# A change to a kernel

A Trainium2 kernel in raw Bass. Each change is traced through the code before it is run; then its result is given, and at the end why.

## The inputs

The reference program's inputs, by name, type and shape:

~~~text
L0_attn_x: float32 [2, 1024, 256]
L0_attn_W_in: float32 [1344, 256]
L0_attn_conv_w: float32 [768, 4]
L0_attn_dt_bias: float32 [64]
L0_attn_A_log: float32 [64]
L0_attn_D: float32 [64]
L0_attn_norm_w: float32 [512]
L0_attn_W_out: float32 [256, 512]
L0_ffn_w_gate: float32 [256, 8]
L0_ffn_w_gate_up: float32 [8, 256, 256]
L0_ffn_w_down: float32 [8, 128, 256]
L0_ffn_w_sh_gate_up: float32 [256, 1024]
L0_ffn_w_sh_down: float32 [512, 256]
L1_attn_w_qkv: float32 [768, 256]
L1_attn_b_qkv: float32 [768]
L1_attn_w_out: float32 [256, 256]
L1_attn_b_out: float32 [256]
L1_ffn_w1: float32 [1024, 256]
L1_ffn_b1: float32 [1024]
L1_ffn_w2: float32 [256, 1024]
L1_ffn_b2: float32 [256]
L2_attn_ln_scale: float32 [256]
L2_attn_ln_bias: float32 [256]
L2_attn_mix_k: float32 [256]
L2_attn_mix_v: float32 [256]
L2_attn_mix_r: float32 [256]
L2_attn_time_first: float32 [256]
L2_attn_time_decay: float32 [256]
L2_attn_Wk: float32 [256, 256]
L2_attn_Wv: float32 [256, 256]
L2_attn_Wr: float32 [256, 256]
L2_attn_Wo: float32 [256, 256]
L2_ffn_wq_gate: int32 [704, 256]
L2_ffn_s_gate: float32 [704]
L2_ffn_wq_up: int32 [704, 256]
L2_ffn_s_up: float32 [704]
L2_ffn_wq_down: int32 [256, 704]
L2_ffn_s_down: float32 [256]
L3_attn_ln1_g: float32 [256]
L3_attn_ln1_b: float32 [256]
L3_attn_ln2_g: float32 [256]
L3_attn_ln2_b: float32 [256]
L3_attn_tm_g: float32 [256]
L3_attn_tm_b: float32 [256]
L3_attn_time_decay: float32 [256]
L3_attn_time_first: float32 [256]
L3_attn_Wk: float32 [256, 256]
L3_attn_Wv: float32 [256, 256]
L3_attn_Wr: float32 [256, 256]
L3_attn_Wo: float32 [256, 256]
L3_attn_bo: float32 [256]
L3_attn_cm_g: float32 [256]
L3_attn_cm_b: float32 [256]
L3_attn_Wck: float32 [256, 1024]
L3_attn_Wcv: float32 [1024, 256]
L3_attn_Wcr: float32 [256, 256]
L3_ffn_router_weight: float32 [8, 256]
L3_ffn_router_bias: float32 [8]
L3_ffn_gate_up_proj: float32 [8, 256, 512]
L3_ffn_gate_up_proj_bias: float32 [8, 512]
L3_ffn_down_proj: float32 [8, 256, 256]
L3_ffn_down_proj_bias: float32 [8, 256]
~~~

## The kernel

This version passes the check below. Parts that the changes do not touch are left out, as marked.

~~~python
from contextlib import ExitStack
import concourse.bass as bass
from concourse import mybir
from concourse.alu_op_type import AluOpType as ALU
F32 = mybir.dt.float32
BF16 = mybir.dt.bfloat16
I32 = mybir.dt.int32
U32 = mybir.dt.uint32
ACT = mybir.ActivationFunctionType
AX = mybir.AxisListType
P = 128
BATCH, SEQ, DIM = 2, 1024, 256
TOKENS = BATCH * SEQ
TILES = TOKENS // P
GROUP = 512
GT = GROUP // P
HALVES = SEQ // GROUP
DK = DIM // P
HID, HEADS, HEAD_P, STATE, CONV_K = 512, 64, 8, 128, 4
# ... lines 20 to 22 left out
N_EXP = 8
SHARED = 4
L0_UNITS = SHARED + N_EXP
COLS = [("conv_w", CONV_BLK * CONV_K), ("D", Z_BLK), ("norm_w", Z_BLK), ("b_qkv", 6), ("b1", 8),
# ... lines 27 to 34 left out
    at, found = 0, {}
# ... lines 36 to 41 left out
L0_ROW_AT, N_L0_ROWS = offsets(L0_ROWS)
# ... lines 43 to 47 left out
class Event:
    def __init__(self, sem, per, credit=0, base=0):
        self.sem, self.per, self.credit, self.base = sem, per, credit, base
    def grant(self, eng):
        eng.sem_inc(self.sem, self.credit)
    def done(self, trip, n=None):
        n = self.per - 1 if n is None else n
        return self.base + self.credit + trip * self.per + n + 1
    def room(self, trip, n=0):
        return self.base + trip * self.per + n + 1
# ... lines 58 to 63 left out
    def wait_filled(self, eng, trip, n):
        eng.wait_ge(self.filled.sem, self.filled.done(trip, n))
# ... lines 66 to 70 left out
def layer0(nc, mem, ctx, io):
    sb, ps, sem = mem.scoped(ctx, "l0")
    BLK = 32
    NB = P // BLK
    PIECES, PH = 4, HEADS // 4
    x, ident, ones = mem.x, mem.ident, mem.ones
    col, row = mem.col, mem.l0_row
    w = mem.l0
    before = sb("before", [P, 1, P])
    after = sb("after", [P, P])
    lower = mem.lower
    exp_a = sb("exp_a", [P, HEADS])
    stats = sb("stats", [P, TILES, 6])
    moments = sb("moments", [P, TILES, 2])
    rstd = sb("rstd", [P, TILES])
    xn = sb("xn", [P, GT, DIM])
    xnT = sb("xnT", [P, DK, GROUP])
# ... lines 88 to 105 left out
    xp = sb("xp", [P, HEADS, 32])
# ... lines 107 to 121 left out
    flat = e[:, :, :, :].rearrange("p a h i -> p (a h i)")
# ... lines 123 to 139 left out
    y_b = Bank(sem, "l0_y_bank", 1 + NCH)
    tok_b = Bank(sem, "l0_tok_bank", 1 + 2 * NCH)
# ... lines 142 to 149 stand in the diff
    pre_ready = Event(sem("l0_pre_ready"), CONV_BLK)
    z_ready = Event(sem("l0_z_ready"), Z_BLK)
# ... lines 152 to 179 left out
    expa_ready = Event(sem("l0_expa_ready"), 1)
# ... lines 181 to 194 left out
    SOFT_AT = 1
    SUMS_AT = 4
# ... lines 197 to 202 stand in the diff
            sp.wait_ge(lc_out, 16 * (g + 1))
            for c in range(NCH):
                n = g * NCH + c
                if n > 0:
                    sp.wait_ge(e_ready.sem, e_ready.done(0, n * PIECES - 1))
                for q in range(NB):
                    rows = lc_d[g, c].rearrange("(q n) -> q n", q=NB)[q:q + 1, :].broadcast_to([BLK, BLK * HEADS])
# ... lines 210 to 216 stand in the diff
        sp.dma_start(l1.w2, io["w2T"].rearrange("(k p) n -> p k n", p=P)).then_inc(l1.sem, 16)
    @block.tensor
    def _(pe):
        def mm(out, lhsT, rhs, start=True, stop=True, **kw):
            return nc.tensor.matmul(out, lhsT, rhs, start=start, stop=stop, **kw)
        def down(g, n):
            u, tiles = down_job(n)
# ... lines 224 to 241 left out
        pe.wait_ge(mem.const_ready, mem.n_const)
        pe.wait_ge(mask_ready.sem, 1)
        with pe.Fori(0, BATCH) as b:
            with pe.Fori(0, HALVES) as half:
                g = b * HALVES + half
                pe.wait_ge(xn_ready.sem, xn_ready.done(g))
                for k, bk in ((0, gate_b), (1, up_b)):
                    bk.wait_room(pe, g, 0)
                    for t in range(GT):
                        last = nc.tensor.transpose(bank[4 + k][:, t * P:(t + 1) * P],
                                                   xn[:, t, k * P:(k + 1) * P], ident[:, :])
# ... lines 253 to 259 stand in the diff
                    for k in range(DK):
                        xt = xnT[:, k, t * P:(t + 1) * P]
                        mm(bank[7][:, 8 * t:8 * t + 8], xt, w.router[:, k, :], k == 0, k == DK - 1)
# ... lines 263 to 275 left out
                pe.wait_ge(w.ffn_sem, 16 * 4)
                for u in range(L0_UNITS):
                    if u >= SHARED:
                        down(g, u - SHARED)
                    if u == SUMS_AT:
# ... lines 281 to 292 left out
                        mm(bank[1][:, 0:256], ones[:, 0:P], a_all).then_inc(off_b.filled.sem, 1)
# ... lines 294 to 306 left out
                def b_and_cb(c):
# ... lines 308 to 311 left out
                    for q in range(NB):
                        part = slice(c * P + q * BLK, c * P + (q + 1) * BLK)
# ... lines 314 to 371 left out
    def _(act):
        act.wait_ge(mem.l0_row_ready, 16)
        nc.scalar.activation(exp_a[:, :], row("A_log"), ACT.Exp).then_inc(expa_ready.sem, 1)
        with act.Fori(0, BATCH) as b:
            with act.Fori(0, HALVES) as half:
# ... lines 377 to 440 left out
                def exps(c, k):
                    n = c * PIECES + k
                    part = bc[:, :, k * PH:(k + 1) * PH]
# ... lines 444 to 455 left out
                for c in range(NCH):
# ... lines 457 to 466 left out
                        place(c + 1)
                        exps(c + 1, PIECES - 1)
# ... lines 469 to 474 stand in the diff
        nc.gpsimd.memset(until[:, :, :], 1.0)
        nc.gpsimd.memset(older[:, :, :], 1.0)
        pool.drain()
        nc.gpsimd.affine_select(out=before[:, 0, :], in_=before[:, 0, :], compare_op=ALU.is_ge, fill=0.0,
                                base=0, pattern=[[1, P]], channel_multiplier=-1)
        nc.gpsimd.affine_select(out=after[:, :], in_=after[:, :], compare_op=ALU.is_gt, fill=0.0,
                                base=0, pattern=[[-1, P]], channel_multiplier=1)
        nc.gpsimd.affine_select(out=within[:, :, :], in_=within[:, :, :], compare_op=ALU.is_ge, fill=0.0,
                                base=0, pattern=[[BLK, NB], [1, BLK]], channel_multiplier=-1)
        nc.gpsimd.affine_select(out=until[:, :, :], in_=until[:, :, :], compare_op=ALU.is_gt, fill=0.0,
                                base=0, pattern=[[0, NB - 1], [-1, P]], channel_multiplier=1)
        nc.gpsimd.affine_select(out=older[:, :, :], in_=older[:, :, :], compare_op=ALU.is_gt, fill=0.0,
                                base=0, pattern=[[BLK, NB], [0, BLK]], channel_multiplier=-1)
        pool.drain()
        nc.gpsimd.affine_select(out=within[:, :, :], in_=within[:, :, :], compare_op=ALU.is_ge, fill=0.0,
                                base=0, pattern=[[-BLK, NB], [0, BLK]], channel_multiplier=1)
# ... lines 491 to 498 stand in the diff
            nc.gpsimd.tensor_scalar(w.out[:, k, :], w.out[:, k, :], col("norm_w", k), None, ALU.mult)
        pool.drain().then_inc(wn_ready.sem, 1)
        with pool.Fori(0, BATCH) as b:
            with pool.Fori(0, HALVES) as half:
                g = b * HALVES + half
                def out_scale(c):
                    pool.wait_ge(ssq_ready.sem, ssq_ready.done(g, c))
                    nc.gpsimd.tensor_tensor(yr[:, 1:2], yr[:, 0:1], mem.neg_half[:, 0:1], ALU.pow).then_inc(
                        yr_ready.sem, 1)
                def differences(c):
                    pool.wait_ge(bc_landed, 16 * NB * (g * NCH + c + 1))
                    for k in range(PIECES):
                        heads = slice(k * PH, (k + 1) * PH)
                        nc.gpsimd.tensor_tensor(bc[:, :, heads], bc[:, :, heads], spread(lc[:, c, heads], 1, BLK),
                                                ALU.subtract).then_inc(dd_ready.sem, 1)
# ... lines 514 to 541 left out
    def _(dve):
        def down_add(g, n):
            u, tiles = down_job(n)
# ... lines 545 to 562 left out
                                           op0=ALU.mult, op1=ALU.add).then_inc(misc_b.freed.sem, 1)
        for bk in (gate_b, up_b, yd_b, off_b, y_b, tok_b, down_b, misc_b):
# ... lines 565 to 597 stand in the diff
                                                   rstd[:, bass.ds(at, 1)], ALU.subtract, ALU.mult)
                last.then_inc(xn_ready.sem, 1)
# ... lines 600 to 765 left out
    def wait_filled(self, eng, trip, job):
        b, n = self.place[job]
        eng.wait_ge(self.filled[b].sem, self.filled[b].done(trip, n))
    def free(self, last, job):
        last.then_inc(self.freed[self.place[job][0]].sem, 1)
HB_TILES = SEQ // P
FFN_BLK = 8
BIT_EPS = 1e-8
def layer1(nc, mem, ctx, io):
    sb, ps, sem = mem.scoped(ctx, "l1")
    x, ident, ones, col, row, w = mem.x, mem.ident, mem.ones, mem.col, mem.row, mem.l1
    stats = sb("stats", [P, TILES, 6])
    moments = sb("moments", [P, TILES, 2])
    rstd = sb("rstd", [P, TILES])
    xn = sb("xn", [P, GT, DIM])
    xnT = sb("xnT", [P, DK, SEQ])
# ... lines 782 to 795 left out
    thr = sb("thr", [P, 2, 2])
    below = pT[:, :, :, :].rearrange("p s a n -> p (s a n)")
    banks = ps("l1_banks", [P, 8, GROUP])
    order = []
    at = 0
    for hf in range(HALVES):
# ... lines 802 to 810 left out
    for qt in range(HB_TILES):
        if qt + 1 < HB_TILES:
            order += score_jobs(qt + 1)
        order += [(("t", qt, i), 4 + i) for i in range(2)]
        if qt > 0:
# ... lines 816 to 823 stand in the diff
    bias_added = Event(sem("l1_bias_added"), HALVES)
    q_ready = Event(sem("l1_q_ready"), DK * HALVES)
    v_ready = Event(sem("l1_v_ready"), 2 * HALVES)
    h_ready = Event(sem("l1_h_ready"), FFN_BLK * HALVES)
    nmax_ready = Event(sem("l1_nmax_ready"), HB_TILES)
    prob_ready = Event(sem("l1_prob_ready"), HB_TILES)
    pT_dve = Event(sem("l1_pT_dve"), HB_TILES)
    pT_act = Event(sem("l1_pT_act"), HB_TILES)
    products = sem("l1_products")
    folded = sem("l1_folded")
    weight_sum = sem("l1_weight_sum")
    weight_mean = sem("l1_weight_mean")
    ternary = sem("l1_ternary")
    block = ctx.enter_context(nc.Block())
    @block.sync
    def _(sp):
        mem.load_l2(sp, io)
    @block.tensor
    def _(pe):
# ... lines 843 to 851 left out
        pe.wait_ge(mem.col_ready, 16)
        for m in range(DK):
            for o in range(DK):
                mm(banks[:, 3, m:m + 1], w.qkv[:, DK + o, m * P:(m + 1) * P], col("b_qkv", o), o == 0, o == DK - 1)
        for o in range(DK):
            last = mm(banks[:, 4, 0:DIM], col("b_qkv", 2 * DK + o).broadcast_to([P, P]), w.out[:, o, :],
                      o == 0, o == DK - 1)
        last.then_inc(products, 1)
# ... lines 860 to 866 stand in the diff
                pe.wait_ge(xn_ready.sem, xn_ready.done(b, hf))
# ... lines 868 to 870 left out
                        last = nc.tensor.transpose(jobs.bank(("xnT", hf, k))[:, t * P:(t + 1) * P],
                                                   xn[:, t, k * P:(k + 1) * P], ident[:, :])
# ... lines 873 to 881 left out
                for t in range(GT // 2):
                    jobs.wait_room(pe, b, ("v", hf, t))
                    for i in range(2):
                        for k in range(DK):
                            at = at0 + (2 * t + i) * P
# ... lines 887 to 892 stand in the diff
                        last = mm(jobs.bank(("f", hf, f)), w.w1[:, k, f * P:(f + 1) * P],
# ... lines 894 to 937 left out
    def _(act):
        act.wait_ge(w.sem, 16 * 4)
        for i, part in enumerate((w.w1, w.w2)):
# ... lines 941 to 944 left out
        with act.Fori(0, BATCH) as b:
# ... lines 946 to 948 left out
                nc.scalar.activation(xnT[:, 1, half], jobs.bank(("xnT", hf, 1)), ACT.Copy).then_inc(xnT_act.sem, 1)
# ... lines 950 to 980 left out
                    turn(qt - 1)
# ... lines 982 to 989 stand in the diff
        pool.wait_ge(folded, 1)
        nc.gpsimd.tensor_tensor(bias_row[:, :], bias_row[:, :], v_bias[:, :], ALU.add)
        pool.drain()
        with pool.Fori(0, BATCH) as b:
            for hf in range(HALVES):
                pool.wait_ge(xn_ready.sem, xn_ready.done(b, hf))
                xg = x[:, bass.ds(b * HB_TILES + hf * GT, GT), :]
                nc.gpsimd.tensor_tensor(xg, xg, spread(bias_row[:, :], 1, GT), ALU.add).then_inc(bias_added.sem, 1)
        w2 = mem.l2
        pool.wait_ge(w2.sem, 16 * 8)
        for part in (w2.gate, w2.up):
            nc.gpsimd.tensor_scalar(part, part.bitcast(I32), ZERO_POINT, None, ALU.subtract)
        downs = [w2.down[0:rows, lo:hi, :] for lo, hi, rows in (
            (0, Q_BLK - 1, P), (Q_BLK - 1, Q_BLK, q_rows(Q_BLK - 1)))]
        for d in downs:
            nc.gpsimd.tensor_scalar(d, d.bitcast(I32), ZERO_POINT, None, ALU.subtract)
        pool.drain()
        for d in downs:
            nc.gpsimd.tensor_tensor(d, d, spread(row("s_down"), 1, d.shape[1])[0:d.shape[0]], ALU.mult)
# ... lines 1009 to 1063 stand in the diff
                    xt = x[:, bass.ds(t0 + 2 * t, 2), :]
                    last = nc.vector.tensor_tensor(xt, xt, jobs.bank(("d", hf, t)).rearrange(
# ... lines 1066 to 1103 left out
def layer2(nc, mem, ctx, io):
    sb, ps, sem = mem.scoped(ctx, "l2")
    x, ident, ones, col, row, w = mem.x, mem.ident, mem.ones, mem.col, mem.row, mem.l2
    stats = sb("stats", [P, TILES, 6])
    moments = sb("moments", [P, TILES, 2])
    rstd = sb("rstd", [P, TILES])
    moments2 = sb("moments2", [P, GT, 2])
    rstd2 = sb("rstd2", [P, GT])
    xn = sb("xn", [P, GT, DIM])
    xnT = sb("xnT", [P, DK, GROUP])
    x2T = sb("x2T", [P, DK, 1 + GROUP])
    keep = sb("keep", [P, 3, DK])
    part = sb("part", [P, DK, GROUP])
# ... lines 1117 to 1134 left out
    ORDER = ["xnT", 0, 1, "x2T", 2, "k", "v", "r", 3, 4, 5, "down", "o"]
    names = []
    for part_ in ORDER:
        if isinstance(part_, int):
            names += [("g", part_), ("u", part_)]
# ... lines 1140 to 1147 stand in the diff
    xT_dve = Event(sem("l2_xT_dve"), 2)
    xT_act = Event(sem("l2_xT_act"), 2)
# ... lines 1150 to 1159 left out
    block = ctx.enter_context(nc.Block())
    @block.sync
    def _(sp):
        mem.load_l3a(sp, io)
        mem.load_l3b(sp, io)
        sp.wait_ge(mem.zeros_ready, 1)
        sp.dma_start(mem.slots_in.rearrange("(n p) d -> p n d", p=P),
                     spread(mem.zeros[:, :], 1, MOE_TILES)).then_inc(mem.cleared, 16)
    @block.tensor
    def _(pe):
# ... lines 1170 to 1179 left out
        with pe.Fori(0, BATCH) as b:
            with pe.Fori(0, HALVES) as half:
# ... lines 1182 to 1198 left out
                pe.wait_ge(xn_ready.sem, xn_ready.done(g, 0))
# ... lines 1200 to 1204 left out
                pe.wait_ge(xn_ready.sem, xn_ready.done(g, 1))
# ... lines 1206 to 1213 left out
                for t in range(GT // 2):
                    jobs.wait_room(pe, g, ("down", t))
# ... lines 1216 to 1232 left out
    def _(act):
        act.wait_ge(mem.col_ready, 16)
        nc.scalar.activation(wdec[:, :], mem.cols[:, COL_AT["time_decay"]:COL_AT["time_decay"] + DK],
                             ACT.Exp).then_inc(decay_exp, 1)
        with act.Fori(0, BATCH) as b:
            with act.Fori(0, HALVES) as half:
                g = b * HALVES + half
                def silu(u):
                    rows = q_rows(u)
                    jobs.wait_filled(act, g, ("g", u))
                    act.wait_ge(h_ready.sem, h_ready.room(g, u))
                    nc.scalar.activation(sg[0:rows, u % 2, :], jobs.bank(("g", u))[0:rows, :], ACT.Silu,
                                         scale=col("s_gate", u)[0:rows, :]).then_inc(silu_ready.sem, 1)
                    jobs.free(act.drain(), ("g", u))
                jobs.wait_filled(act, g, ("xnT", 1))
                nc.scalar.activation(xnT[:, 1, :], jobs.bank(("xnT", 1)), ACT.Copy).then_inc(xT_act.sem, 1)
                jobs.free(act.drain(), ("xnT", 1))
                silu(0)
                silu(1)
                jobs.wait_filled(act, g, ("x2T", 1))
                act.wait_ge(reset_done.sem, reset_done.done(b))
                nc.scalar.activation(x2T[:, 1, 1:], jobs.bank(("x2T", 1)), ACT.Identity, bias=col("ln_bias", 1),
                                     scale=col("ln_scale", 1)).then_inc(xT_act.sem, 1)
                jobs.free(act.drain(), ("x2T", 1))
                silu(2)
                for name, dst in (("k", kk), ("v", vv)):
                    for n in range(DK):
                        jobs.wait_filled(act, g, (name, n))
                        nc.scalar.activation(dst[:, n, :], jobs.bank((name, n)), ACT.Copy).then_inc(kvr_ready.sem, 1)
                        jobs.free(act.drain(), (name, n))
                for n in range(DK):
                    jobs.wait_filled(act, g, ("r", n))
                    nc.scalar.activation(rr[:, n, :], jobs.bank(("r", n)), ACT.Sigmoid).then_inc(kvr_ready.sem, 1)
                    jobs.free(act.drain(), ("r", n))
                for n, buf in enumerate((c1, c2, e2, e1)):
                    act.wait_ge(arg_ready.sem, arg_ready.done(g, n))
                    nc.scalar.activation(buf[:, :, :], buf[:, :, :], ACT.Exp).then_inc(exp_ready.sem, 1)
                for u in range(3, Q_BLK):
                    silu(u)
# ... lines 1272 to 1279 stand in the diff
                pool.wait_ge(moments2_ready.sem, moments2_ready.done(g))
                nc.gpsimd.tensor_tensor(rstd2[:, :], moments2[:, :, 1], mem.neg_half[:, 0:GT], ALU.pow).then_inc(
                    rstd2_ready.sem, 1)
                xg = x[:, bass.ds(g * GT, GT), :]
                nc.gpsimd.tensor_tensor(xg, xg, xn[:, :, :], ALU.add).then_inc(skip_added.sem, 1)
    @block.vector
    def _(dve):
# ... lines 1287 to 1304 stand in the diff
        with dve.Fori(0, BATCH) as b:
            nc.vector.memset(x2T[:, :, 0:1], 0.0)
# ... lines 1307 to 1310 left out
            with dve.Fori(0, HALVES) as half:
# ... lines 1312 to 1320 left out
                def add(name):
                    for t in range(GT // 2):
                        jobs.wait_filled(dve, g, (name, t))
                        xt = x[:, bass.ds(g * GT + 2 * t, 2), :]
                        last = nc.vector.tensor_tensor(xt, xt, jobs.bank((name, t)).rearrange(
# ... lines 1326 to 1331 stand in the diff
                                                   rstd[:, bass.ds(at, 1)], ALU.subtract, ALU.mult)
                last.then_inc(xn_ready.sem, 1)
                dve.drain()
                for t in range(GT):
                    nc.vector.bn_stats(stats[:, t, :], xn[:, t, :])
# ... lines 1337 to 1343 left out
                nc.vector.tensor_copy(xnT[:, 0, :], jobs.bank(("xnT", 0))).then_inc(xT_dve.sem, 1)
# ... lines 1345 to 1349 left out
                last.then_inc(xn_ready.sem, 1)
# ... lines 1351 to 1381 left out
                nc.vector.tensor_tensor(c2[:, :, :], kk[:, :, :], pmax[:, :, 1:], ALU.subtract).then_inc(
# ... lines 1383 to 1391 left out
                nc.vector.tensor_tensor(e1[:, :, :], pmax[:, :, 0:GROUP], q[:, :, :], ALU.subtract).then_inc(
# ... lines 1393 to 1445 left out
def layer3(nc, mem, ctx, io, out):
    sb, ps, sem = mem.scoped(ctx, "l3")
    x, ident, ones, col, row, w = mem.x, mem.ident, mem.ones, mem.col, mem.row, mem.l3
    stats = sb("stats", [P, GT, 6])
    moments = sb("moments", [P, GT, 2])
    rstd = sb("rstd", [P, GT])
    xn = sb("xn", [P, TILES, DIM])
    tmp = sb("tmp", [P, GT, DIM])
    xnT = sb("xnT", [P, DK, GROUP])
# ... lines 1455 to 1500 left out
    flat = xnT[:, :, :].rearrange("p a n -> p (a n)").rearrange("p (a d) -> p a d", d=DIM)
# ... lines 1502 to 1543 left out
        elif step == "vc":
            names += [("vc", n, t) for t in range(GT // 2)]
# ... lines 1546 to 1553 stand in the diff
    turns = [(step, n) for step, n in PLAN if step in ("turn_x", "turn_l", "turn_c")]
    turned_at = {step: i for i, step in enumerate(turns)}
# ... lines 1556 to 1574 left out
    added = Event(sem("l3_added"), TILES)
    out_written = sem("out_written")
    vmix_ready = Event(sem("l3_vmix_ready"), BATCH)
    u_row_ready = Event(sem("l3_u_row_ready"), BATCH)
# ... lines 1579 to 1582 left out
    block = ctx.enter_context(nc.Block())
    @block.sync
    def _(sp):
        sp.dma_start(bias_f[:, :], io["l3_bias"]).then_inc(bias_moved, 16)
        sp.wait_ge(bias_split, 1)
        for i in range(3):
            sp.dma_start(bias_d[i, 0:n_gu].rearrange("(p c) -> p c", p=P), bias_p[:, i, 0:32]).then_inc(bias_moved, 16)
            sp.dma_start(bias_d[i, n_gu:].rearrange("(p c) -> p c", p=P), bias_p[:, i, 32:48]).then_inc(bias_moved, 16)
        sp.wait_ge(bias_moved, 16 * 7)
        sp.dma_start(gu_bias[:, :, :].rearrange("a e n -> a (e n)"), bias_d[:, 0:n_gu]).then_inc(bias_moved, 16)
        sp.dma_start(dn_bias[:, :, :].rearrange("a e n -> a (e n)"), bias_d[:, n_gu:]).then_inc(bias_moved, 16)
        def load(i):
            sp.dma_start(xg[i % 3], mem.slots_in[i * P:(i + 1) * P, :]).then_inc(xg_landed[i % 3], 16)
        sp.wait_ge(scattered, 16 * TOP_K * TILES)
        for i in range(3):
            load(i)
        for i in range(MOE_TILES + 2):
            if i + 3 < MOE_TILES:
                jobs.wait_filled(sp, 0, ("tx", i))
                load(i + 3)
            if i >= 2:
                n = i - 2
                sp.wait_ge(oe_ready.sem, oe_ready.done(0, n))
                sp.dma_start(mem.slots_out[n * P:(n + 1) * P, :], oe[n % 2]).then_inc(oe_out[n % 2], 16)
        out_d = out.rearrange("(g t p) d -> g p t d", p=P, t=GT)
        for g in range(GROUPS):
            sp.wait_ge(added.sem, added.done(0, (g + 1) * GT - 1))
            sp.dma_start(out_d[g], x[:, g * GT:(g + 1) * GT, :]).then_inc(out_written, 16)
        sp.wait_ge(out_written, 16 * GROUPS)
    @block.tensor
    def _(pe):
# ... lines 1614 to 1756 left out
            nc.scalar.activation(xnT[:, 1, :], jobs.bank(("xnT", g, 1)), ACT.Copy).then_inc(turned_act.sem, 1)
# ... lines 1758 to 1918 left out
            nc.vector.tensor_copy(xnT[:, 0, :], jobs.bank(("xnT", g, 0))).then_inc(turned_dve.sem, 1)
# ... lines 1920 to 2141 left out
        self.region, self.at = region, 0
    def __call__(self, blocks, width):
        part = self.region[:, self.at:self.at + blocks * width]
        self.at += blocks * width
        return part.rearrange("p (a b) -> p a b", a=blocks)
class Memory(Named):
    def __init__(self, nc, ctx):
        self.nc, self.ctx = nc, ctx
    def scoped(self, ctx, prefix):
        nc = self.nc
        def sb(name, shape, dt=F32):
            return ctx.enter_context(nc.sbuf_tensor(f"{prefix}_{name}", shape, dt))
        def ps(name, shape, dt=F32):
            return ctx.enter_context(nc.psum_tensor(name, shape, dt))
        def sem(name):
            return self.ctx.enter_context(nc.semaphore(name))
        return sb, ps, sem
    def after_l0(self):
        sb, _, sem = self.scoped(self.ctx, "mid")
# ... lines 2161 to 2170 left out
        w.down = take(Q_BLK, DIM)
        w.sem = sem("w_l2")
# ... lines 2173 to 2176 left out
        w.sem, w.loads = sem("w_l3"), 9
        take = Taker(self.region_a)
        w.gate_up = take(N_EXP * DK, 2 * I_BLK * P)
        w.down = take(N_EXP * I_BLK, DIM)
        w.router = take(DK, N_EXP)
# ... lines 2182 to 2186 left out
    def load_l2(self, sp, io):
        w = self.l2
        sp.dma_start(self.rows[:, :], io["rows"].broadcast_to([P, N_ROWS])).then_inc(self.row_ready, 16)
        for part, name in ((w.gate, "wq_gateT"), (w.up, "wq_upT")):
            sp.dma_start(part.bitcast(I32), io[name].rearrange("(k p) n -> p k n", p=P)).then_inc(w.sem, 16)
        full = (Q_BLK - 1) * P
        down = w.down.bitcast(I32)
        sp.dma_start(down[:, 0:Q_BLK - 1, :], io["wq_downT"][0:full, :].rearrange("(k p) n -> p k n", p=P)).then_inc(
            w.sem, 16)
        sp.dma_start(down[0:QH - full, Q_BLK - 1, :], io["wq_downT"][full:QH, :]).then_inc(w.sem, 16)
        for part, name in ((w.k, "l2_Wk"), (w.v, "l2_Wv"), (w.r, "l2_Wr"), (w.o, "l2_Wo")):
            sp.dma_start(part, io[name].rearrange("(k p) n -> p k n", p=P)).then_inc(w.sem, 16)
    def load_l3a(self, sp, io):
        w = self.l3
        for part, name in ((w.gate_up, "l3_gate_up"), (w.down, "l3_down"), (w.router, "l3_router")):
            sp.dma_start(part, io[name].rearrange("(k p) n -> p k n", p=P)).then_inc(w.sem, 16)
    def load_l3b(self, sp, io):
        w = self.l3
        for part, name in ((w.v, "l3_Wv"), (w.r, "l3_Wr"), (w.o, "l3_Wo"), (w.cr, "l3_Wcr"), (w.ck, "l3_Wck"),
                           (w.cv, "l3_Wcv")):
            sp.dma_start(part, io[name].rearrange("(k p) n -> p k n", p=P)).then_inc(w.sem, 16)
    def col(self, name, n=0):
        at = COL_AT[name] + n
        return self.cols[:, at:at + 1]
    def l0_row(self, name):
        at = L0_ROW_AT[name]
        return self.l0_rows[:, at:at + dict(L0_ROWS)[name]]
# ... lines 2214 to 2220 stand in the diff
    mem.ones = sb("ones", [P, P])
    mem.neg_half = sb("neg_half", [P, TILES])
    mem.lower = sb("lower", [P, N_EXP, N_EXP])
    mem.cols = sb("cols", [P, N_COLS])
    mem.l0_rows = sb("l0_rows", [P, N_L0_ROWS])
    mem.x_ready, mem.col_ready = sem("x_ready"), sem("col_ready")
    mem.l0_row_ready, mem.row_ready = sem("l0_row_ready"), sem("row_ready")
    mem.moments_ready, mem.rstd_ready = sem("moments_ready"), sem("rstd_ready")
    mem.const_ready, mem.n_const = sem("const_ready"), 1
    mem.region_a = sb("region_a", [P, 13088])
    mem.region_b = sb("region_b", [P, 6144])
    w = mem.l0 = Named()
    take = Taker(mem.region_a)
    w.win = take(DK, D_IN)
    w.router = take(DK, N_EXP)
    w.gate_up = take(N_EXP * DK, 256)
    w.sh_gate_up = take(DK, 1024)
    w.down = take(L0_UNITS, DIM)
    w.out = take(Z_BLK, DIM)
    take = Taker(mem.region_b)
    l1 = mem.l1 = Named()
    l1.qkv = take(3 * DK, DIM)
    l1.out = take(DK, DIM)
    mem.l0_e = take(4, 512).rearrange("p a (h i) -> p a h i", h=16)
    mem.l0_bc = take(32, HEADS)
    l1.w1 = mem.region_a[:, 0:DK * FFN_BLK * P].rearrange("p (a b) -> p a b", a=DK)
    at = DK * (D_IN + N_EXP)
    l1.w2 = mem.region_a[:, at:at + FFN_BLK * DIM].rearrange("p (a b) -> p a b", a=FFN_BLK)
    l1.sem = sem("w_l1")
    w.in_sem, w.gate_sem, w.ffn_sem, w.out_sem = sem("w_in"), sem("w_gate"), sem("w_ffn"), sem("w_out")
    def gu(u, k, i):
        if u >= SHARED:
            return w.gate_up[:, (u - SHARED) * DK + k, i * P:(i + 1) * P]
# ... lines 2254 to 2294 stand in the diff
        for layer in (layer1, layer2):
            with ExitStack() as ctx:
                layer(nc, mem, ctx, io)
        with ExitStack() as ctx:
            layer3(nc, mem, ctx, io, out)
def lay_out(v):
# ... lines 2301 to 2323 left out
    cols = np.ascontiguousarray(np.concatenate([parts[n] for n, _ in COLS], axis=1))
# ... lines 2325 to 2328 left out
    gate_up = v["L3_ffn_gate_up_proj"]
# ... lines 2330 to 2348 left out
def kernel(**inputs):
# ... lines 2350 to 2354 left out
    io = {n: nc.dram_tensor(n, a.shape, mybir.dt.from_np(a.dtype), kind="ExternalInput").ap()
# ... lines 2356 to 2360 left out
~~~

## The check

Each version is built for the chip and then run in the instruction-level simulator with its race detector on. The run must end, and the outputs must be finite and agree with the reference within bounds. A version can fail by a data race, a semaphore race, a deadlock, NaN or inf, wrong values, a read of memory that it has not written, or a refusal by the build. The simulator fills memory that was never written with NaN and refuses most reads of bytes that still belong to an earlier tile. The race detector takes semaphore waits and drains, with what follows from them, as order. Queue order serves between TensorE's matmuls and transposes, except in the row-tile case below; on another engine it does not order a compute instruction's write after an earlier compute instruction's read, whatever the distance. It also counts as data races, when nothing orders them, two engines on one PSUM bank and 32-partition quadrant, reads included; two matmuls from different row tiles of one tiling mode into one bank and quadrant; and two Pool instructions in which different Q7 cores both read or both write the same 16 partitions, the cores being counted from each operand's start partition. A wait on an engine's compute instruction covers its earlier compute instructions. Most reads of SBUF or PSUM bytes last written under another tensor's name are refused, padding included.

## Change 1, to the kernel above

~~~diff
--- before.py
+++ after.py
@@ -142,8 +142,8 @@
     EARLY = 2 * SHARED
     down_b = Bank(sem, "l0_down_bank", EARLY + (LATE + 2) // SPREAD)
     misc_b = Bank(sem, "l0_misc_bank", 2 + 2 * NCH)
-    moments_ready = Event(mem.moments_ready, 1, base=0)
-    rstd_ready = Event(mem.rstd_ready, 1, base=0)
+    moments_ready = Event(mem.moments_ready, TILES // GT, base=0 * (TILES // GT))
+    rstd_ready = Event(mem.rstd_ready, TILES // GT, base=0 * (TILES // GT))
     xn_ready = Event(sem("l0_xn_ready"), 1)
     xnT_dve = Event(sem("l0_xnT_dve"), 1)
     xnT_act = Event(sem("l0_xnT_act"), 1)
@@ -197,6 +197,23 @@
     block = ctx.enter_context(nc.Block())
     @block.sync
     def _(sp):
+        x_d = io["x"].rearrange("(g t p) d -> g p t d", p=P, t=GT)
+        sp.dma_start(x[:, 0:GT, :], x_d[0]).then_inc(w.gate_sem, 16)
+        sp.dma_start(w.router, io["w_gate"].rearrange("(k p) n -> p k n", p=P)).then_inc(w.gate_sem, 16)
+        for g in range(1, TILES // GT):
+            sp.dma_start(x[:, g * GT:(g + 1) * GT, :], x_d[g]).then_inc(mem.x_ready, 16)
+        sp.dma_start(w.win, io["W_inT"].rearrange("(k p) n -> p k n", p=P)).then_inc(w.in_sem, 16)
+        sp.dma_start(mem.l0_rows[:, :], io["l0_rows"].broadcast_to([P, N_L0_ROWS])).then_inc(mem.l0_row_ready, 16)
+        sp.dma_start(mem.cols[:, :], io["cols"]).then_inc(mem.col_ready, 16)
+        sp.dma_start(w.sh_gate_up, io["w_sh_gate_up"].rearrange("(k p) n -> p k n", p=P)).then_inc(w.ffn_sem, 16)
+        sp.dma_start(w.gate_up,
+                     io["w_gate_up"].rearrange("(ek p) f -> p ek f", p=P)).then_inc(w.ffn_sem, 16)
+        sp.dma_start(w.down[:, 0:SHARED, :], io["w_sh_down"].rearrange("(e p) n -> p e n", p=P)).then_inc(w.ffn_sem, 16)
+        sp.dma_start(w.down[:, SHARED:, :], io["w_down"].rearrange("(e p) n -> p e n", p=P)).then_inc(w.ffn_sem, 16)
+        sp.dma_start(w.out, io["W_outT"].rearrange("(k p) n -> p k n", p=P)).then_inc(w.out_sem, 16)
+        l1 = mem.l1
+        sp.dma_start(l1.qkv, io["w_qkv"].rearrange("(k p) n -> p k n", p=P)).then_inc(l1.sem, 16)
+        sp.dma_start(l1.out, io["w_attn_outT"].rearrange("(k p) n -> p k n", p=P)).then_inc(l1.sem, 16)
         for g in range(TOKENS // GROUP):
             sp.wait_ge(lc_ready.sem, lc_ready.done(g))
             sp.dma_start(lc_d[g].rearrange("c (p h) -> p c h", p=P), lc[:, :, :]).then_inc(lc_out, 16)
@@ -210,7 +227,6 @@
                     sp.dma_start(bc[q * BLK:(q + 1) * BLK, :, :].rearrange("p i h -> p (i h)"), rows).then_inc(
                         bc_landed, 16)
         last = TOKENS // GROUP - 1
-        l1 = mem.l1
         sp.wait_ge(up_b.filled.sem, up_b.filled.done(last, 5))
         sp.dma_start(l1.w1, io["w1T"].rearrange("(k p) n -> p k n", p=P)).then_inc(l1.sem, 16)
         sp.wait_ge(up_b.filled.sem, up_b.filled.done(last, WIDE - 1))
@@ -253,7 +269,7 @@
                     last.then_inc(bk.filled.sem, 1)
                 pe.wait_ge(xnT_dve.sem, xnT_dve.done(g))
                 pe.wait_ge(xnT_act.sem, xnT_act.done(g))
-                pe.wait_ge(w.gate_sem, 16)
+                pe.wait_ge(w.gate_sem, 32)
                 pe.wait_ge(w.in_sem, 16)
                 misc_b.wait_room(pe, g, 0)
                 for t in range(GT):
@@ -469,6 +485,16 @@
                     square(c)
     @block.gpsimd
     def _(pool):
+        nc.gpsimd.memset(mem.neg_half[:, :], -0.5)
+        nc.gpsimd.memset(mem.lower[:, :, :], 1.0)
+        nc.gpsimd.memset(mem.ones[:, :], 1.0)
+        nc.gpsimd.memset(mem.ident[:, :], 0.0)
+        pool.drain()
+        nc.gpsimd.affine_select(out=mem.ident[:, :], in_=mem.ident[:, :], compare_op=ALU.not_equal, fill=1.0,
+                                base=0, pattern=[[-1, P]], channel_multiplier=1)
+        nc.gpsimd.affine_select(out=mem.lower[:, :, :], in_=mem.lower[:, :, :], compare_op=ALU.is_gt, fill=0.0,
+                                base=0, pattern=[[1, N_EXP], [-1, N_EXP]], channel_multiplier=0)
+        pool.drain().then_inc(mem.const_ready, 1)
         nc.gpsimd.memset(before[:, :, :], 1.0)
         nc.gpsimd.memset(after[:, :], 1.0)
         nc.gpsimd.memset(within[:, :, :], 1.0)
@@ -491,8 +517,11 @@
         nc.gpsimd.affine_select(out=until[:, :, :], in_=until[:, :, :], compare_op=ALU.is_gt, fill=0.0,
                                 base=BLK, pattern=[[BLK, NB - 1], [0, P]], channel_multiplier=-1)
         pool.drain().then_inc(mask_ready.sem, 1)
-        pool.wait_ge(moments_ready.sem, moments_ready.done(0))
-        nc.gpsimd.tensor_tensor(rstd[:, :], moments[:, :, 1], mem.neg_half[:, :], ALU.pow).then_inc(rstd_ready.sem, 1)
+        for n in range(TILES // GT):
+            pool.wait_ge(moments_ready.sem, moments_ready.done(0, n))
+            tiles = slice(n * GT, (n + 1) * GT)
+            nc.gpsimd.tensor_tensor(rstd[:, tiles], moments[:, tiles, 1], mem.neg_half[:, tiles], ALU.pow).then_inc(
+                rstd_ready.sem, 1)
         pool.wait_ge(mem.col_ready, 16)
         pool.wait_ge(w.out_sem, 16)
         for k in range(Z_BLK):
@@ -565,33 +594,37 @@
             bk.freed.grant(dve)
         for ev in (conv_ready, hid_ready, group_done, state_ready, strip_done):
             ev.grant(dve)
-        dve.wait_ge(mem.col_ready, 16)
+        nc.vector.memset(xp[:, :, :], 0.0)
+        dve.wait_ge(w.gate_sem, 32)
+        for n in range(TILES // GT):
+            if n == 1:
+                dve.wait_ge(mem.x_ready, 16 * (TILES // GT - 1))
+            for t in range(n * GT, (n + 1) * GT):
+                nc.vector.bn_stats(stats[:, t, :], x[:, t, :])
+            dve.drain()
+            for t in range(n * GT, (n + 1) * GT):
+                nc.vector.bn_aggr(moments[:, t, :], stats[:, t, :])
+            dve.drain()
+            tiles = slice(n * GT, (n + 1) * GT)
+            nc.vector.tensor_scalar(moments[:, tiles, 1], moments[:, tiles, 1], 1e-5, None, ALU.add).then_inc(
+                moments_ready.sem, 1)
         dve.wait_ge(mem.const_ready, mem.n_const)
         dve.wait_ge(mask_ready.sem, 1)
-        dve.wait_ge(expa_ready.sem, 1)
-        dve.wait_ge(mem.l0_row_ready, 16)
         for q in range(NB):
             rows = slice(q * BLK, (q + 1) * BLK)
             nc.vector.tensor_copy(diag[rows, :], before[rows, 0, rows])
             nc.vector.tensor_copy(turn[:, q, :].rearrange("p (s e) -> p s e", s=4),
                                   ident[:, :].rearrange("p (s r e) -> p s r e", s=4, r=NB)[:, :, q, :])
-        dve.wait_ge(mem.x_ready, 16 * (TILES // GT))
-        for t in range(TILES):
-            nc.vector.bn_stats(stats[:, t, :], x[:, t, :])
-        dve.drain()
-        for t in range(TILES):
-            nc.vector.bn_aggr(moments[:, t, :], stats[:, t, :])
-        dve.drain()
-        nc.vector.tensor_scalar(moments[:, :, 1], moments[:, :, 1], 1e-5, None, ALU.add).then_inc(
-            moments_ready.sem, 1)
-        nc.vector.memset(xp[:, :, :], 0.0)
-        dve.wait_ge(rstd_ready.sem, rstd_ready.done(0))
+        dve.wait_ge(mem.col_ready, 16)
+        dve.wait_ge(expa_ready.sem, 1)
+        dve.wait_ge(mem.l0_row_ready, 16)
         with dve.Fori(0, BATCH) as b:
             nc.vector.memset(pre[:, :, 0:CONV_K - 1], 0.0)
             nc.vector.memset(st[:, :], 0.0)
             dve.drain().then_inc(reset_done.sem, 1)
             with dve.Fori(0, HALVES) as half:
                 g = b * HALVES + half
+                dve.wait_ge(rstd_ready.sem, rstd_ready.done(0, g))
                 for t in range(GT):
                     at = g * GT + t
                     last = nc.vector.tensor_scalar(xn[:, t, :], x[:, at, :], moments[:, at, 0:1],
@@ -816,8 +849,8 @@
             order.append((("o", qt - 1), 6 + (qt - 1) % 2))
     order.append((("o", HB_TILES - 1), 6 + (HB_TILES - 1) % 2))
     jobs = Jobs(mem, banks, BATCH, order)
-    moments_ready = Event(mem.moments_ready, 1, base=1)
-    rstd_ready = Event(mem.rstd_ready, 1, base=1)
+    moments_ready = Event(mem.moments_ready, TILES // GT, base=1 * (TILES // GT))
+    rstd_ready = Event(mem.rstd_ready, TILES // GT, base=1 * (TILES // GT))
     xn_ready = Event(sem("l1_xn_ready"), HALVES)
     xnT_dve = Event(sem("l1_xnT_dve"), HALVES)
     xnT_act = Event(sem("l1_xnT_act"), HALVES)
@@ -860,7 +893,6 @@
         pe.wait_ge(weight_sum, 1)
         mm(banks[:, 0, 0:2], ones[:, :], wabs[:, :]).then_inc(weight_mean, 1)
         pe.wait_ge(folded, 1)
-        pe.wait_ge(ternary, 1)
         with pe.Fori(0, BATCH) as b:
             for hf in range(HALVES):
                 at0 = hf * GROUP
@@ -887,6 +919,7 @@
                             last = mm(jobs.bank(("v", hf, t))[:, i * DIM:(i + 1) * DIM], xnT[:, k, at:at + P],
                                       w_vo[:, k, :], k == 0, k == DK - 1)
                     jobs.fill(last, ("v", hf, t))
+                pe.wait_ge(ternary, 1)
                 for f in range(FFN_BLK):
                     jobs.wait_room(pe, b, ("f", hf, f))
                     for k in range(DK):
@@ -982,8 +1015,11 @@
             turn(HB_TILES - 1)
     @block.gpsimd
     def _(pool):
-        pool.wait_ge(moments_ready.sem, moments_ready.done(0))
-        nc.gpsimd.tensor_tensor(rstd[:, :], moments[:, :, 1], mem.neg_half[:, :], ALU.pow).then_inc(rstd_ready.sem, 1)
+        for n in range(TILES // GT):
+            pool.wait_ge(moments_ready.sem, moments_ready.done(0, n))
+            tiles = slice(n * GT, (n + 1) * GT)
+            nc.gpsimd.tensor_tensor(rstd[:, tiles], moments[:, tiles, 1], mem.neg_half[:, tiles], ALU.pow).then_inc(
+                rstd_ready.sem, 1)
         pool.wait_ge(mem.row_ready, 16)
         nc.gpsimd.tensor_tensor(bias_row[:, :], row("b_out"), row("b2"), ALU.add)
         pool.drain()
@@ -1009,55 +1045,68 @@
     @block.vector
     def _(dve):
         jobs.grant(dve)
-        for t in range(TILES):
-            nc.vector.bn_stats(stats[:, t, :], x[:, t, :])
-        dve.drain()
-        for t in range(TILES):
-            nc.vector.bn_aggr(moments[:, t, :], stats[:, t, :])
-        dve.drain()
-        nc.vector.tensor_scalar(moments[:, :, 1], moments[:, :, 1], 1e-5, None, ALU.add).then_inc(
-            moments_ready.sem, 1)
+        def statistics(n):
+            for t in range(n * GT, (n + 1) * GT):
+                nc.vector.bn_stats(stats[:, t, :], x[:, t, :])
+            dve.drain()
+            for t in range(n * GT, (n + 1) * GT):
+                nc.vector.bn_aggr(moments[:, t, :], stats[:, t, :])
+            dve.drain()
+            tiles = slice(n * GT, (n + 1) * GT)
+            nc.vector.tensor_scalar(moments[:, tiles, 1], moments[:, tiles, 1], 1e-5, None, ALU.add).then_inc(
+                moments_ready.sem, 1)
+        def norm(b, hf):
+            t0 = b * HB_TILES + hf * GT
+            dve.wait_ge(rstd_ready.sem, rstd_ready.done(0, b * HALVES + hf))
+            for t in range(GT):
+                at = t0 + t
+                last = nc.vector.tensor_scalar(xn[:, t, :], x[:, at, :], moments[:, at, 0:1],
+                                               rstd[:, at:at + 1], ALU.subtract, ALU.mult)
+            last.then_inc(xn_ready.sem, 1)
+        statistics(0)
+        statistics(1)
+        norm(0, 0)
         dve.wait_ge(products, 1)
         nc.vector.tensor_copy(w_qk[:, :, :].rearrange("p k n -> p (k n)"), banks[:, 1, :])
         nc.vector.tensor_copy(w_vo[:, :, :].rearrange("p k n -> p (k n)"), banks[:, 2, :])
         nc.vector.tensor_copy(q_bias[:, :], banks[:, 3, 0:DK])
         nc.vector.tensor_copy(v_bias[:, :], banks[:, 4, 0:DIM])
-        dve.drain().then_inc(folded, 1)
         dve.wait_ge(weight_mean, 1)
         n_w = DIM * FFN_BLK * P
         nc.vector.tensor_scalar(thr[:, 0, :], banks[:, 0, 0:2], 1.0 / n_w, BIT_EPS, ALU.mult, ALU.max)
-        dve.drain()
-        nc.vector.tensor_scalar(thr[:, 1, :], thr[:, 0, :], -0.5, None, ALU.mult)
-        dve.drain()
-        nc.vector.tensor_scalar(thr[:, 0, :], thr[:, 0, :], 0.5, None, ALU.mult)
-        dve.drain()
-        for i, part in enumerate((w.w1, w.w2)):
-            flat = part.rearrange("p a n -> p (a n)")
-            nc.vector.tensor_scalar(below[:, :], flat, thr[:, 1, i:i + 1], None, ALU.is_lt)
-            dve.drain()
-            nc.vector.scalar_tensor_tensor(out=flat, in0=flat, scalar=thr[:, 0, i:i + 1], in1=below[:, :],
-                                           op0=ALU.is_gt, op1=ALU.subtract)
-            dve.drain()
-        dve.drain().then_inc(ternary, 1)
-        dve.wait_ge(mem.row_ready, 16)
-        dve.wait_ge(rstd_ready.sem, rstd_ready.done(0))
-        with dve.Fori(0, BATCH) as b:
+        dve.drain().then_inc(folded, 1)
+        def quantise():
+            nc.vector.tensor_scalar(thr[:, 1, :], thr[:, 0, :], -0.5, None, ALU.mult)
+            dve.drain()
+            nc.vector.tensor_scalar(thr[:, 0, :], thr[:, 0, :], 0.5, None, ALU.mult)
+            dve.drain()
+            for i, part in enumerate((w.w1, w.w2)):
+                flat = part.rearrange("p a n -> p (a n)")
+                nc.vector.tensor_scalar(below[:, :], flat, thr[:, 1, i:i + 1], None, ALU.is_lt)
+                dve.drain()
+                nc.vector.scalar_tensor_tensor(out=flat, in0=flat, scalar=thr[:, 0, i:i + 1], in1=below[:, :],
+                                               op0=ALU.is_gt, op1=ALU.subtract)
+                dve.drain()
+            dve.drain().then_inc(ternary, 1)
+        for b in range(BATCH):
             for hf in range(HALVES):
                 t0 = b * HB_TILES + hf * GT
-                for t in range(GT):
-                    at = t0 + t
-                    last = nc.vector.tensor_scalar(xn[:, t, :], x[:, at, :], moments[:, at, 0:1],
-                                                   rstd[:, bass.ds(at, 1)], ALU.subtract, ALU.mult)
-                last.then_inc(xn_ready.sem, 1)
                 jobs.wait_filled(dve, b, ("xnT", hf, 0))
                 nc.vector.tensor_copy(xnT[:, 0, hf * GROUP:(hf + 1) * GROUP], jobs.bank(("xnT", hf, 0))).then_inc(xnT_dve.sem, 1)
                 jobs.free(dve.drain(), ("xnT", hf, 0))
+                if b == 0 and hf == 0:
+                    quantise()
                 for t in range(GT // 2):
                     jobs.wait_filled(dve, b, ("v", hf, t))
                     at = hf * GT + 2 * t
                     nc.vector.tensor_copy(v[:, at:at + 2, :], jobs.bank(("v", hf, t)).rearrange(
                         "p (t d) -> p t d", t=2)).then_inc(v_ready.sem, 1)
                     jobs.free(dve.drain(), ("v", hf, t))
+                if b * HALVES + hf + 1 < BATCH * HALVES:
+                    if b * HALVES + hf + 2 < BATCH * HALVES:
+                        statistics(b * HALVES + hf + 2)
+                    jobs.wait_filled(dve, b, ("xnT", hf, 1))
+                    norm((b * HALVES + hf + 1) // HALVES, (hf + 1) % HALVES)
                 dve.wait_ge(bias_added.sem, bias_added.done(b, hf))
                 for t in range(GT // 2):
                     jobs.wait_filled(dve, b, ("d", hf, t))
@@ -1140,8 +1189,8 @@
         else:
             names += [(part_, k) for k in range(2)]
     jobs = Jobs(mem, banks, BATCH * HALVES, [(n, i % 8) for i, n in enumerate(names)])
-    moments_ready = Event(mem.moments_ready, 1, base=2)
-    rstd_ready = Event(mem.rstd_ready, 1, base=2)
+    moments_ready = Event(mem.moments_ready, TILES // GT, base=2 * (TILES // GT))
+    rstd_ready = Event(mem.rstd_ready, TILES // GT, base=2 * (TILES // GT))
     moments2_ready = Event(sem("l2_moments2_ready"), 1)
     rstd2_ready = Event(sem("l2_rstd2_ready"), 1)
     xn_ready = Event(sem("l2_xn_ready"), 2)
@@ -1272,8 +1321,11 @@
     @block.gpsimd
     def _(pool):
         nc.gpsimd.memset(mem.zeros[:, :], 0.0).then_inc(mem.zeros_ready, 1)
-        pool.wait_ge(moments_ready.sem, moments_ready.done(0))
-        nc.gpsimd.tensor_tensor(rstd[:, :], moments[:, :, 1], mem.neg_half[:, :], ALU.pow).then_inc(rstd_ready.sem, 1)
+        for n in range(TILES // GT):
+            pool.wait_ge(moments_ready.sem, moments_ready.done(0, n))
+            tiles = slice(n * GT, (n + 1) * GT)
+            nc.gpsimd.tensor_tensor(rstd[:, tiles], moments[:, tiles, 1], mem.neg_half[:, tiles], ALU.pow).then_inc(
+                rstd_ready.sem, 1)
         with pool.Fori(0, BATCH) as b:
             with pool.Fori(0, HALVES) as half:
                 g = b * HALVES + half
@@ -1287,18 +1339,21 @@
         jobs.grant(dve)
         dve.wait_ge(mem.col_ready, 16)
         h_ready.grant(dve)
-        for t in range(TILES):
-            nc.vector.bn_stats(stats[:, t, :], x[:, t, :])
-        dve.drain()
-        for t in range(TILES):
-            nc.vector.bn_aggr(moments[:, t, :], stats[:, t, :])
-        dve.drain()
-        nc.vector.tensor_scalar(moments[:, :, 1], moments[:, :, 1], 1e-5, None, ALU.add).then_inc(
-            moments_ready.sem, 1)
+        def statistics(n):
+            for t in range(n * GT, (n + 1) * GT):
+                nc.vector.bn_stats(stats[:, t, :], x[:, t, :])
+            dve.drain()
+            for t in range(n * GT, (n + 1) * GT):
+                nc.vector.bn_aggr(moments[:, t, :], stats[:, t, :])
+            dve.drain()
+            tiles = slice(n * GT, (n + 1) * GT)
+            nc.vector.tensor_scalar(moments[:, tiles, 1], moments[:, tiles, 1], 1e-5, None, ALU.add).then_inc(
+                moments_ready.sem, 1)
+        for n in range(TILES // GT):
+            statistics(n)
         mix0 = COL_AT["mix_k"]
         nc.vector.tensor_scalar(keep[:, :, :].rearrange("p a b -> p (a b)"), mem.cols[:, mix0:mix0 + 3 * DK],
                                 -1.0, 1.0, ALU.mult, ALU.add)
-        dve.wait_ge(rstd_ready.sem, rstd_ready.done(0))
         dve.wait_ge(decay_exp, 1)
         nc.vector.tensor_scalar(wdec[:, :], wdec[:, :], -1.0, None, ALU.mult)
         dve.drain()
@@ -1326,6 +1381,7 @@
                             "p (t d) -> p t d", t=2), ALU.add)
                         jobs.free(last, (name, t))
                     dve.drain()
+                dve.wait_ge(rstd_ready.sem, rstd_ready.done(0, g))
                 for t in range(GT):
                     at = g * GT + t
                     last = nc.vector.tensor_scalar(xn[:, t, :], x[:, at, :], moments[:, at, 0:1],
@@ -1546,8 +1602,8 @@
     jobs = Jobs(mem, banks, 1, [(n, i % 8) for i, n in enumerate(names)])
     norm_steps = [(step, n) for step, n in PLAN if step in ("nx", "nl", "nm", "turn", "nc")]
     norm_at = {step: i for i, step in enumerate(norm_steps)}
-    moments_ready = Event(mem.moments_ready, len(norm_steps), base=3)
-    rstd_ready = Event(mem.rstd_ready, len(norm_steps), base=3)
+    moments_ready = Event(mem.moments_ready, len(norm_steps), base=3 * (TILES // GT))
+    rstd_ready = Event(mem.rstd_ready, len(norm_steps), base=3 * (TILES // GT))
     normed = [(step, n) for step, n in PLAN if step in ("nx", "nm", "nc")]
     normed_at = {step: i for i, step in enumerate(normed)}
     normed_ready = Event(sem("l3_normed_ready"), len(normed))
@@ -2214,7 +2270,7 @@
     def row(self, name):
         at = ROW_AT[name]
         return self.rows[:, at:at + dict(ROWS)[name]]
-def start_up(nc, mem, ctx, io):
+def start_up(mem):
     sb, _, sem = mem.scoped(mem.ctx, "all")
     mem.x = sb("x", [P, TILES, DIM])
     mem.ident = sb("ident", [P, P])
@@ -2254,41 +2310,10 @@
         at = i * 512 + u * P
         return w.sh_gate_up[:, k, at:at + P]
     w.gu = gu
-    x_d = io["x"].rearrange("(g t p) d -> g p t d", p=P, t=GT)
-    block = ctx.enter_context(nc.Block())
-    @block.sync
-    def _(sp):
-        for g in range(TILES // GT):
-            sp.dma_start(mem.x[:, g * GT:(g + 1) * GT, :], x_d[g]).then_inc(mem.x_ready, 16)
-        sp.dma_start(mem.l0_rows[:, :], io["l0_rows"].broadcast_to([P, N_L0_ROWS])).then_inc(mem.l0_row_ready, 16)
-        sp.dma_start(mem.cols[:, :], io["cols"]).then_inc(mem.col_ready, 16)
-        sp.dma_start(w.router, io["w_gate"].rearrange("(k p) n -> p k n", p=P)).then_inc(w.gate_sem, 16)
-        sp.dma_start(w.win, io["W_inT"].rearrange("(k p) n -> p k n", p=P)).then_inc(w.in_sem, 16)
-        sp.dma_start(w.out, io["W_outT"].rearrange("(k p) n -> p k n", p=P)).then_inc(w.out_sem, 16)
-        sp.dma_start(w.gate_up,
-                     io["w_gate_up"].rearrange("(ek p) f -> p ek f", p=P)).then_inc(w.ffn_sem, 16)
-        sp.dma_start(w.sh_gate_up, io["w_sh_gate_up"].rearrange("(k p) n -> p k n", p=P)).then_inc(w.ffn_sem, 16)
-        sp.dma_start(w.down[:, SHARED:, :], io["w_down"].rearrange("(e p) n -> p e n", p=P)).then_inc(w.ffn_sem, 16)
-        sp.dma_start(w.down[:, 0:SHARED, :], io["w_sh_down"].rearrange("(e p) n -> p e n", p=P)).then_inc(w.ffn_sem, 16)
-        sp.dma_start(l1.qkv, io["w_qkv"].rearrange("(k p) n -> p k n", p=P)).then_inc(l1.sem, 16)
-        sp.dma_start(l1.out, io["w_attn_outT"].rearrange("(k p) n -> p k n", p=P)).then_inc(l1.sem, 16)
-    @block.gpsimd
-    def _(pool):
-        nc.gpsimd.memset(mem.lower[:, :, :], 1.0)
-        nc.gpsimd.memset(mem.ones[:, :], 1.0)
-        nc.gpsimd.memset(mem.ident[:, :], 0.0)
-        nc.gpsimd.memset(mem.neg_half[:, :], -0.5)
-        pool.drain()
-        nc.gpsimd.affine_select(out=mem.ident[:, :], in_=mem.ident[:, :], compare_op=ALU.not_equal, fill=1.0,
-                                base=0, pattern=[[-1, P]], channel_multiplier=1)
-        nc.gpsimd.affine_select(out=mem.lower[:, :, :], in_=mem.lower[:, :, :], compare_op=ALU.is_gt, fill=0.0,
-                                base=0, pattern=[[1, N_EXP], [-1, N_EXP]], channel_multiplier=0)
-        pool.drain().then_inc(mem.const_ready, 1)
 def build(nc, io, out):
     with ExitStack() as whole:
         mem = Memory(nc, whole)
-        with ExitStack() as ctx:
-            start_up(nc, mem, ctx, io)
+        start_up(mem)
         with ExitStack() as ctx:
             layer0(nc, mem, ctx, io)
         mem.after_l0()
~~~

### Trace

1. Hunks in the diff's order.
- L0 events: `moments_ready`, `rstd_ready` get per 4 (TILES // GT = 16 / 4), base 0.
- L0 sync: the start-up DMAs move in; x group 0 and `w.router` share `w.gate_sem`, groups 1 to 3 use `x_ready`.
- `l1 = mem.l1` moves up.
- L0 PE: `w.gate_sem` wait 16 to 32.
- L0 Pool: constants move in; `pow` split in four groups.
- L0 DVE: `xp` memset first, statistics per group, waits reordered, `rstd_ready` wait inside the loop.
- L1 events: base 4.
- L1 PE: `ternary` wait moves before the "f" jobs.
- L1 Pool: `pow` in four groups.
- L1 DVE: `statistics`, `norm`, `quantise`; `folded` after the first `thr` write; Fori becomes a Python loop; the `row_ready` wait goes.
- L2: base 8, the same split on Pool and DVE.
- L3: base 12.
- `start_up` loses its Block.

2. Counts. Each of L0, L1, L2 increments each semaphore 4 times. `done(0, n)` = base + n + 1 gives 1..4, 5..8, 9..12, and L3 starts at 12. In L1, `statistics(0)`, `(1)`, then (2) at (b0,hf0) and (3) at (b0,hf1) make four, in order. Each semaphore has one incrementing engine per layer. The totals agree.

3. Can a DMA wait be met by a partial set? `gate_sem` has two DMAs, and both DVE and PE wait for 32, the full count. `x_ready` has three, and DVE waits for 16·3 = 48 at n == 1. The Trainium skill, DMA: Bandwidth & Descriptors, warns that intermediate values on a shared semaphore say nothing; no printed wait uses one. `ffn_sem` 64 and `l1.sem` 64 are unchanged. PE reads xn only after `xn_ready`, which follows DVE's waits.

4. L0 Pool. `neg_half` is memset, drained, then read by `pow` on Pool after further drains. PE and DVE wait `const_ready`. Does `pow` on group n collide with DVE on group n+1? Pool reads `moments[:, tiles n, 1]` after the increment carried by the last writer. DVE writes other tiles of `moments`. The DVE norm reads `moments[:, at, 0:1]` from drained `bn_aggr`, and `rstd` of group g behind `rstd_ready.done(0, g)`. `stats` tiles are disjoint per group. This closes, and L2 has the same shape with base 8.

5. The lost start-up Block. Whatever order its boundary gave PE and DVE on constants is now given by `const_ready`. ACT waits `l0_row_ready` before `exp_a`. DVE still waits `col_ready`, `expa_ready` and `l0_row_ready` before the loop; the `diag`/`turn` copies need only `ident` and `before`, covered by `const_ready` and `mask_ready`. Any ACT uses of `ones`, `cols` or `lower` inside the loop are left out. They would follow bank waits on PE, which follow `xn_ready` and hence DVE's waits. The `xp` memset is followed by drains.

6. L1 start: deadlock? DVE: statistics 0 and 1, `norm(0,0)` waits rstd 5. Pool: `pow` 0 waits moments 5, given. DVE then waits `products` and `weight_mean` from PE, which depend on the weights and on ACT's `weight_sum`, not on DVE. `folded` follows. `thr[:, 0, :]` reads `banks[:, 0]` before the drain that increments `folded`, and PE waits `folded` before any job writes a bank. That covers banks 0 to 4, a cover formerly given by `ternary`.

7. L1 Pool order: all four `pow` calls come before the bias loop. `pow` 2 needs moments 7, `pow` 3 needs moments 8. DVE trip (0,0): copies xnT, quantises, copies v, `statistics(2)` gives 7, `norm(0,1)` waits rstd `done(0,1)` = 6, available. Then comes `dve.wait_ge(bias_added.sem, bias_added.done(b, hf))` with (0,0), value 1.

8. Who increments `bias_added`? Only Pool, in `with pool.Fori(0, BATCH)`, after `xg + bias_row`. On Pool's queue that loop stands after `for n in range(TILES // GT): pool.wait_ge(moments_ready.sem, moments_ready.done(0, n))`. At n = 3 Pool waits for 4 + 3 + 1 = 8. When does the semaphore reach 8? It is 4 on entry, 5 and 6 after the first two calls, and 7 after `statistics(2)` in trip (0,0): b·HALVES + hf + 2 = 2 < 4. `statistics(3)` is issued in trip (0,1): 1 + 2 = 3 < 4. Trip (0,1) lies after the `bias_added` wait of trip (0,0) in DVE's program. DVE waits for `bias_added` ≥ 1, Pool waits for `moments_ready` ≥ 8, and each increment lies behind the other wait. No other engine increments `mem.moments_ready` in this layer. `bias_added` is a plain Event with credit 0, so `done(0,0)` = 0 + 0 + 0 + 0 + 1 = 1, and the semaphore starts at 0. The cycle is closed on every schedule.

9. Does a race come earlier in L1? `quantise` uses `below`, an alias of `pT`, at (0,0), before any attention work; it drains each step. It rewrites `w.w1`, `w.w2`, which ACT read before `weight_sum`, ordered through PE's `weight_mean`. PE waits `ternary` before the "f" matmuls; the "d" matmuls follow in queue order. DVE waits for the v jobs and copies them only after `quantise`, which needs nothing from PE at that point.

10. `norm(0,1)` overwrites `xn`. PE's transposes of half 0 read `xn`; DVE has waited for ("xnT",0,0) and now ("xnT",0,1), so both sets have completed. Pool reads x, not `xn`, in L1. `statistics(2)` reads x tiles 8..11, and `norm(0,1)` tiles 4..7. Pool's bias add to group g waits `xn_ready.done(b, hf)`, which follows DVE's reads of that group. In fact Pool never reaches it. `xn_ready` increments remain one per group in order. The dropped `row_ready` wait matters only if DVE reads `row(...)`; those lines are left out, and Pool keeps its own wait.

11. Operand legality. `rstd[:, at:at + 1]` with Python integers is a plain pointer scalar in SBUF, fp32 like the other scalar. `jobs.wait_filled(dve, b, ...)` with an integer b gives constants. In L0 and L2, `rstd_ready.done(0, g)` with a loop expression is the form `done(g)` already takes: base + g + 1. No tensor is added, so no space sum is needed. L2 and L3 are not reached.

12. Weighing. L0 traces clean on the printed lines: full-count DMA waits and per-group handoffs. The L1 accesses before the stall are ordered by `folded`, `ternary` and the two xnT waits. The certain fault is the cycle of step 8: DVE stands at `bias_added` ≥ 1 in trip (0,0), and Pool stands at `moments_ready` ≥ 8, which only DVE's next trip supplies. A race in left-out L0 lines from the removed Block is possible but not shown. The forecast is a deadlock in layer 1.

Verdict before the run: it deadlocks (chance of passing: 3 in 100).

### Result

The version deadlocked.

~~~text
DeadlockException: Deadlock detected!
simulate(): machine quiescent with 8 timeline(s) still parked — deadlock:
  Core 0: PL waits for DVE, DVE waits for PL.
  The program has branches, so an instruction said to be still to come may never run.
  Core 0: PL is stuck at I-3209 (TensorTensor, kernel.py:1021): moments_ready (Sem104) is 7 and must be >= 8. DVE I-3365 (TensorScalarPtr, kernel.py:1056) would add 1, but comes 19 instructions after I-3342, where DVE is stuck; 24 more instructions would add to it.
  Core 0: DVE is stuck at I-3342 (EventSemaphore, just before kernel.py:1114): l1_bias_added (Sem188) is 0 and must be >= 1. PL I-3226 (TensorTensor, kernel.py:1033) would add 1, but comes 9 instructions after I-3209, where PL is stuck; 1 more instruction would add to it.
  Core 0: SP is stuck at I-3629 (EventSemaphore, just before kernel.py:2258): barrier_Pool_Activation_PE_DVE_SP_release (Sem97) is 0 and must be >= 1. PL I-3632 (EventSemaphore, just before kernel.py:1323) would add 4, but comes 25 instructions after I-3209, where PL is stuck; 2 more instructions would add to it.
  Core 0: ACT is stuck at I-3065 (Activation, kernel.py:986): psum_filled2 (Sem170) is 2 and must be >= 3. PE I-2560 (Matmult, kernel.py:877) adds 1 on each pass of its loop, and PE is stuck in that loop at I-2663; 43 more instructions would add to it.
  ... the rest is left out
~~~

## Trying a fix

Step 8 found this cycle: PL's line is its n = 3 wait, moments_ready 7 against 4 + 3 + 1 = 8; DVE's line is l1_bias_added 0 against 1. The repair must interleave Pool's powers with its bias adds; L0 and L2 issue all statistics before their loops.

~~~diff
--- before.py
+++ after.py
@@ -1016,9 +1016,11 @@
     @block.gpsimd
     def _(pool):
-        for n in range(TILES // GT):
+        def power(n):
             pool.wait_ge(moments_ready.sem, moments_ready.done(0, n))
             tiles = slice(n * GT, (n + 1) * GT)
             nc.gpsimd.tensor_tensor(rstd[:, tiles], moments[:, tiles, 1], mem.neg_half[:, tiles], ALU.pow).then_inc(
                 rstd_ready.sem, 1)
+        power(0)
+        power(1)
         pool.wait_ge(mem.row_ready, 16)
         nc.gpsimd.tensor_tensor(bias_row[:, :], row("b_out"), row("b2"), ALU.add)
@@ -1027,9 +1029,11 @@
         nc.gpsimd.tensor_tensor(bias_row[:, :], bias_row[:, :], v_bias[:, :], ALU.add)
         pool.drain()
-        with pool.Fori(0, BATCH) as b:
+        for b in range(BATCH):
             for hf in range(HALVES):
                 pool.wait_ge(xn_ready.sem, xn_ready.done(b, hf))
                 xg = x[:, bass.ds(b * HB_TILES + hf * GT, GT), :]
                 nc.gpsimd.tensor_tensor(xg, xg, spread(bias_row[:, :], 1, GT), ALU.add).then_inc(bias_added.sem, 1)
+                if b * HALVES + hf + 2 < BATCH * HALVES:
+                    power(b * HALVES + hf + 2)
         w2 = mem.l2
         pool.wait_ge(w2.sem, 16 * 8)
~~~

Pool trip g adds the bias to group g, then takes power g + 2, whose statistics DVE issues before its bias_added wait of trip g. norm for group g + 1 needs a power from Pool's preceding trip, or one of the first two. Every semaphore keeps its four increments, and no tensor is added. The risk is a race in left-out attention lines or in L2, which the stall hid; the printed handoffs close. Chance of passing: 83 in 100.

The patched version passed the check.

The pass confirms that interleaving the powers with the bias adds cures the wait cycle, and that the simulator finds nothing behind it in the left-out lines or L2; the patched version was not run on a chip. Of the forecast, "Every semaphore keeps its four increments" is false: `folded` and `ternary` have one each; in layer 1 `moments_ready`, `rstd_ready` and `bias_added` have four. That the repair "must interleave" Pool's powers with its bias adds is too strict: if DVE issued all four groups of statistics before its first `bias_added` wait, that would break the cycle too. Pool's Fori is given up for a Python loop, and powers 2 and 3 now follow bias adds 0 and 1.

## Why change 1 failed

The deciding rule comes from the code: a wait cannot be met when every increment that could meet it stands behind a wait that depends on it. Before the change, all statistics came first, with a single increment ahead of any `bias_added` wait. A chip would hang too (not run): the Trainium skill, Debugging Trainium Hangs, names unsatisfiable semaphore waits as a cause of hangs.

The trace in hindsight. Step 8 decided it, and its values match the message. Step 5 rested on left-out ACT lines, step 6 on the left-out source of `weight_sum`, step 9 on the left-out "d" matmuls, step 10 on left-out DVE lines that might read `row(...)`. The patched version still has no start-up Block, has the `ternary` wait in its new place and has no `row_ready` wait on DVE in layer 1. Its pass shows that the checker finds no race there, which settles the doubt of step 12 for the simulator only. The trace named no second fault, and the run showed none.

To carry over. When a producer's work is split into groups and spread through its loop, check whether the consumer engine still waits for all groups up front. Then confirm that no group's increment stands behind a producer's wait on something that the consumer does only after waiting for that group.
